# A change to a kernel

A Trainium2 kernel in raw Bass. Each change is traced through the code before it is run; then its result is given, and at the end why.

## The inputs

From the reference program:

~~~python
kernel_name = 'mk_xattn_ffn_d1_seqx_r4_8e1ab7'
~~~

The reference program's inputs, by name, type and shape:

~~~text
x: float32 [64, 256, 256]
ctx_1024: float32 [64, 120, 256]
L0_xattn_Wq: float32 [256, 256]
L0_xattn_bq: float32 [256]
L0_xattn_Wk: float32 [256, 256]
L0_xattn_bk: float32 [256]
L0_xattn_Wv: float32 [256, 256]
L0_xattn_bv: float32 [256]
L0_xattn_ln_gamma: float32 [256]
L0_xattn_ln_beta: float32 [256]
L0_ffn_gate_w: float32 [16, 256]
L0_ffn_expert_w: float32 [16, 256, 256]
L0_ffn_expert_b: float32 [16, 256]
~~~

## The kernel

This version passes the check below. Parts that the changes do not touch are left out, as marked.

~~~python
from contextlib import ExitStack
import concourse.bass as bass
from concourse import mybir
F32 = mybir.dt.float32
BF16 = mybir.dt.bfloat16
I32 = mybir.dt.int32
U32 = mybir.dt.uint32
ALU = mybir.AluOpType
ACT = mybir.ActivationFunctionType
AX_X = mybir.AxisListType.X
P = 128
NB, S, D = 64, 256, 256
SC = 120
NH = 16
E = 16
NT = S // P
KC = D // P
TOK = NB * S
SCALE = (D // NH) ** -0.5
EPS = 1e-5
ROW = D + 4
W_COL, ID_COL = D, D + 2
PAD = P
REGION = TOK + 2 * PAD
TILES = TOK // P + E
SPARE = E // 2 * REGION
ROWS = SPARE + E * P
PAD_ID = TOK
OUT_ROWS = TOK + 2 * E * P
U = 4
LEAD, LOOPS = 8, (NB - 4 - 8) // U
V = 12
PAIRS = V // 2
TRIPS = TILES // V
TAILS = 2 * E // 4
LOG_EXP_SET = 6
class Batch:
    def __init__(self, i, c):
        self.i, self.c = i, c
    def __sub__(self, n):
        return Batch(self.i, self.c - n)
    def __add__(self, n):
        return Batch(self.i, self.c + n)
    def exists(self, low=0):
        return self.i is not None or low <= self.c < NB
    def times(self, k, plus=0):
        n = k * self.c + plus
        return n if self.i is None else self.i * (k * U) + n
    def uses(self, bufs, k):
        n = k * (self.c // bufs + 1)
        return n if self.i is None else self.i * (k * U // bufs) + n
    def buf(self, bufs):
        return self.c % bufs
def settle(eng, passed):
    eng.sem_inc(passed, 1)
def dense_steps(eng, step, low, high):
    for s in range(low, LEAD):
        step(Batch(None, s))
    with eng.Fori(0, LOOPS) as i:
        for j in range(U):
            step(Batch(i, LEAD + j))
    for s in range(LEAD + LOOPS * U, high):
        step(Batch(None, s))
def expert_bodies(eng, body, k, peel_first=False, peel_last=False):
    if peel_first:
        body(k, 0)
    with eng.Fori(int(peel_first), TRIPS - int(peel_last)) as i:
        body(k, i)
    if peel_last:
        body(k, TRIPS - 1)
def load_values(nc, eng, name, source, count, max_val):
    regs = [eng.alloc_register(f"{name}{n}") for n in range(count)]
    def load(at):
        eng.load(regs, source(at))
        return [nc.snap(r, min_val=0, max_val=max_val) for r in regs]
    return load
def build(nc, x, ctx_t, wkv_t, wq_t, gate_t, we_t, bkv, be, bq, gamma, beta, out):
    bins = [nc.dram_tensor(f"bins{k}", [ROWS, ROW], F32, kind="Internal").ap() for k in range(2)]
    bkv_dram = nc.dram_tensor("bkv_dram", [3, 2 * D], BF16, kind="Internal").ap()
    be_dram = nc.dram_tensor("be_dram", [3, E * D], BF16, kind="Internal").ap()
    def parts_as_rows(dram):
        return dram.rearrange("n (p m) -> p n m", p=P)
    with ExitStack() as ctx:
        def sb(name, shape, dt=F32):
            return ctx.enter_context(nc.sbuf_tensor(name, shape, dt))
        def ps(name, shape, dt=F32):
            return ctx.enter_context(nc.psum_tensor(name, shape, dt))
        def sem(name):
            return ctx.enter_context(nc.semaphore(name))
# ... lines 90 to 92 left out
        before = sb("before", [P, P], BF16)
        not_before = sb("not_before", [P, P], BF16)
        head_mask = sb("head_mask", [P, KC, P])
        iota_e = sb("iota_e", [P, E])
# ... lines 97 to 112 left out
        gamma_sb = sb("gamma_sb", [P, D])
# ... lines 114 to 123 left out
        kvm = sb("kvm", [P, KC, P])
        att = sb("att", [P, NT, D])
        scaled = sb("scaled", [P, NT, D])
        x_beta = sb("x_beta", [P, 2, NT, D])
        x1 = sb("x1", [P, 2, NT, D])
        rows = sb("rows", [P, 4, NT, ROW])
        h2_t = sb("h2_t", [P, KC, NT, P])
        st = sb("st", [P, 3, NT, 6])
        mv = sb("mv", [P, 3, 2, NT, 2])
        lnv = sb("lnv", [P, 3, NT])
        rstd = sb("rstd", [P, 3, 2, NT])
        nmr = sb("nmr", [P, 3, NT])
        top = sb("top", [P, NT, 8])
        top_i = sb("top_i", [P, NT, 8], U32)
        top_f = sb("top_f", [P, NT, 2])
        neg_max = sb("neg_max", [P, NT])
        gap = sb("gap", [P, NT])
        exps = sb("exps", [P, NT, E])
        sums = sb("sums", [P, NT])
        exp_gap = sb("exp_gap", [P, NT])
        onehot = sb("onehot", [P, 2, NT, 2, E], BF16)
        picked = sb("picked", [P, NT * 2, E])
        signed_pos = sb("signed_pos", [P, NT * 2])
        pos = sb("pos", [P, 2, NT, 2], I32)
# ... lines 148 to 166 left out
        ps_mg = ps("ps_mg", [P, 512])
        ps_att = ps("ps_att", [P, NT, D])
        ps_h2t = ps("ps_h2t", [P, KC, NT, P])
        ps_rank = ps("ps_rank", [P, 512])
        ktv = ps_mg[:, 0:D]
        logits = ps_mg[:, D:D + NT * E].rearrange("p (t e) -> p t e", e=E)
        rank = ps_rank[:, 0:NT * 2 * E].rearrange("p (t c e) -> p t c e", t=NT, e=E)
# ... lines 174 to 181 left out
        s_passed = [sem(f"passed_by_{n}") for n in ("dve", "pool")]
# ... lines 183 to 192 left out
        s_x1w = [sem(f"x1_written{n}") for n in range(2)]
        s_row = [sem(f"rows_scattered{n}") for n in range(4)]
        s_st = [sem(f"stats{n}_ready") for n in range(3)]
        s_mv = [sem(f"moments{n}_ready") for n in range(3)]
        s_ln = [sem(f"log_var{n}_ready") for n in range(3)]
        s_rstd = [sem(f"rstd{n}_ready") for n in range(3)]
        s_nmr = {0: sem("shift0_ready"), 2: sem("shift2_ready")}
        s_h = sem("h_ready")
# ... lines 201 to 206 left out
        s_pm = sem("ktv_multiplied")
        s_m = sem("ktv_masked")
        s_patt = sem("attention_multiplied")
        s_att = sem("attention_residual_ready")
        s_scaled = sem("scaled_ready")
        s_xb = sem("x_beta_ready")
        s_x1 = sem("x1_ready")
        s_h2 = sem("h2_ready")
# ... lines 215 to 217 left out
        s_top = sem("top_values_ready")
        s_topi = sem("top_indices_ready")
        s_gap = sem("gap_ready")
        s_topf = sem("indices_as_floats")
        s_oh = sem("onehot_ready")
        s_exp = sem("exps_ready")
        s_w0 = sem("first_weight_ready")
        s_w1 = sem("second_weight_ready")
        s_id = sem("ids_advanced")
        s_prk = sem("ranks_ready")
        s_pick = sem("rank_picked")
        s_sum = sem("signed_position_ready")
        s_pos = sem("positions_ready")
# ... lines 231 to 245 left out
        def batch_of(view, b):
            if b.i is None:
                return view[b.c]
            return view[bass.ds(b.times(1), 1)].rearrange("o p a d -> (o p) a d")
        def bin_ends(eng, k, low, high):
            eng.wait_ge(s_pad, 1)
            load = load_values(nc, eng, f"pad{k}_", lambda at: pad_at[0:1, k, low:high], high - low, SPARE - P)
            return {low + n: at for n, at in enumerate(load(0))}
        def fill(eng, k, ends):
            for e, at in ends.items():
                eng.dma_start(bins[k][bass.ds(at, P), :], pad_rows[:, e, :]).then_inc(s_padw[k], 16)
        block = ctx.enter_context(nc.Block())
        @block.sync
        def _(sp):
            def load(b):
                n = b.buf(4)
                if b.i is not None or b.c >= 4:
                    sp.wait_ge(s_xb, (b - 4).times(1, 1))
                    sp.wait_ge(s_h, (b - 4).times(1, 1))
                    sp.wait_ge(s_pkv, (b - 4).times(1, 1))
                sp.dma_start(x_sb[:, n], batch_of(x_v, b)).then_inc(s_x[n], 16)
                sp.dma_start(c_sb[:, n], batch_of(ctx_t, b)).then_inc(s_c[n], 16)
# ... lines 268 to 272 left out
            sp.dma_start(beta_sb[:], beta.partition_broadcast(P)).then_inc(s_w[3], 16)
            sp.dma_start(gamma_sb[:], gamma.partition_broadcast(P)).then_inc(s_w[3], 16)
            sp.dma_start(wg[:], gate_t.rearrange("(c p) n -> p c n", p=P)).then_inc(s_w[3], 16)
            for n in range(1, 4):
# ... lines 277 to 282 left out
            sp.dma_start(be_in[:], be.rearrange("(p n) -> p n", p=P)).then_inc(s_be_in, 16)
            def prepare_experts(step):
                if step == 1:
                    sp.wait_ge(s_split, 10)
# ... lines 287 to 300 left out
                if step in (LEAD - 2, LEAD - 1):
                    sp.wait_ge(s_const, 1)
                    sp.dma_start(bins[step % 2][SPARE:ROWS, :].rearrange("(j p) d -> p j d", p=P),
                                 spare_rows[:]).then_inc(s_init, 16)
            def step(s):
                p = s - 1
                if p.exists():
                    sp.wait_ge(s_x1, p.times(1, 1))
                    sp.dma_start(batch_of(out_v, p), x1[:, p.buf(2)]).then_inc(s_x1w[p.buf(2)], 16)
                nxt = s + 4
                if nxt.exists():
                    load(nxt)
                if s.i is None and s.c < LEAD:
                    prepare_experts(s.c)
            dense_steps(sp, step, 0, NB + 1)
            fill(sp, 0, bin_ends(sp, 0, 0, E // 2))
            for n in range(4):
                sp.wait_ge(s_row[n], 64 * (NB // 4))
            sp.wait_ge(s_init, 16 * (TAILS + 2))
            sp.wait_ge(s_table, 2)
            first_rows = load_values(nc, sp, "first_row", lambda at: table[0:1, 0, at[0], bass.ds(at[1], V)],
                                     V, ROWS - P)
            def load_rows(k, i):
                firsts = first_rows((k, i * V))
                if isinstance(i, int) and i == 0:
                    sp.wait_ge(s_padw[k], E * 16)
                for j in range(PAIRS):
                    if not (isinstance(i, int) and k == 0):
                        sp.wait_ge(s_add[j], i * 32 + 32 * k * TRIPS)
                    for t in range(2):
                        sp.dma_start(row_in[:, 2 * j + t, :],
                                     bins[k][bass.ds(firsts[2 * j + t], P), :]).then_inc(s_in[j], 16)
# ... lines 333 to 336 left out
            for n in range(2):
                sp.wait_ge(s_x1w[n], 16 * (NB // 2))
        @block.gpsimd
        def _(pool):
            steps = [0]
            def done(ins):
                steps[0] += 1
                ins.then_inc(s_step, 1)
                pool.wait_ge(s_step, steps[0])
# ... lines 346 to 354 left out
            G = D // NH
# ... lines 356 to 378 left out
            pool.wait_ge(s_w[3], 48)
            def step(s):
                if s.exists():
                    n = s.buf(2)
                    pool.wait_ge(s_x[s.buf(4)], s.uses(4, 16))
                    if s.i is not None or s.c >= 2:
                        pool.wait_ge(s_x1, (s - 2).times(1, 1))
                    pool.tensor_tensor(x_beta[:, n], x_sb[:, s.buf(4)],
                                       beta_sb[:].unsqueeze(1).to_broadcast([P, NT, D]),
                                       ALU.add).then_inc(s_xb, 1)
                f = s - 3
                if f.exists():
                    pool.wait_ge(s_w1, f.times(1, 1))
                    pool.wait_ge(s_id, f.times(1, 1))
                    pool.wait_ge(s_pos, f.times(1, 1))
                    settle(pool, s_passed[1])
                    for t in range(NT):
                        for k in range(2):
                            pool.indirect_dma_start(
                                out=bins[k], in_=rows[:, f.buf(4), t, :],
                                out_offset=bass.IndirectOffsetOnAxis(ap=pos[:, f.buf(2), t, k:k + 1], axis=0),
                                in_offset=None).then_inc(s_row[f.buf(4)], 16)
            dense_steps(pool, step, 0, NB + 3)
            for n in range(2):
                pool.wait_ge(s_x1w[n], 16 * (NB // 2))
            def add(k, i):
                for j in range(PAIRS):
                    pool.wait_ge(s_y, i * PAIRS + (k * TRIPS * PAIRS + j + 1))
                    settle(pool, s_passed[1])
                    for t in range(2 * j, 2 * j + 2):
                        pool.indirect_dma_start(
                            out=out, in_=y[:, t, :],
                            out_offset=bass.IndirectOffsetOnAxis(
                                ap=row_in[:, t, ID_COL:ID_COL + 1].bitcast(I32), axis=0),
                            in_offset=None, compute_op=ALU.add).then_inc(s_add[j], 16)
            expert_bodies(pool, add, 0)
            for j in range(PAIRS):
# ... lines 416 to 418 left out
        def _(pe):
# ... lines 420 to 422 left out
            def project_kv(s):
                n = s.buf(4)
                pe.wait_ge(s_c[n], s.uses(4, 16))
                if s.i is not None or s.c >= 1:
                    pe.wait_ge(s_kv, (s - 1).times(1, 1))
                elif s.c == 0:
                    pe.wait_ge(s_w[0], 16)
                    pe.wait_ge(s_kvb, 16)
                    pe.wait_ge(s_zero, 3)
                for c in range(KC):
                    pe.matmul(ps_kv[0:SC, :], c_sb[:, n, c, :], wkv[:, c, :], start=(c == 0), stop=False)
                pe.matmul(ps_kv[0:SC, :], ones_bf[:, 0:SC], bkv_rows[:], start=False, stop=True).then_inc(s_pkv, 1)
            def attend(b):
                pe.wait_ge(s_q, b.times(2, 2))
                pe.wait_ge(s_m, b.times(1, 1))
                if b.i is not None or b.c >= 1:
                    pe.wait_ge(s_att, (b - 1).times(1, 1))
                for t in range(NT):
                    for c in range(KC):
                        mm = pe.matmul(ps_att[:, t, c * P:(c + 1) * P], q_t[:, c, t, :], kvm[:, c, :],
                                       start=True, stop=True)
                mm.then_inc(s_patt, 1)
            def transpose_h(b):
                pe.wait_ge(s_h, b.times(1, 1))
                if b.i is not None or b.c >= 1:
                    pe.wait_ge(s_ht, (b - 1).times(1, 1))
                for c in range(KC):
                    for t in range(NT):
                        mm = pe.transpose(ps_ht[:, c, t, :], h[:, b.buf(4), t, c * P:(c + 1) * P], ident[:])
                mm.then_inc(s_pht, 1)
            def multiply_ktv(b):
                pe.wait_ge(s_kv, b.times(1, 1))
                if b.i is not None or b.c >= 3:
                    pe.wait_ge(s_topi, (b - 3).times(1, 1))
                    pe.wait_ge(s_exp, (b - 3).times(1, 1))
                for c in range(KC):
                    mm = pe.matmul(ktv[:, c * P:(c + 1) * P], kv[:, 0, c * P:(c + 1) * P],
                                   kv[:, 1, c * P:(c + 1) * P], start=True, stop=True)
                mm.then_inc(s_pm, 1)
            def project_q(b, dc):
                if dc == 0:
                    if b.i is None and b.c == 0:
                        pe.wait_ge(s_w[2], 32)
                    pe.wait_ge(s_ht, b.times(1, 1))
                if b.i is not None or b.c >= 1:
                    pe.wait_ge(s_q, (b - 1).times(2, dc + 1))
                for c in range(KC):
                    mm = pe.matmul(ps_q[dc][:, 0:S], wq[:, c, dc * P:(dc + 1) * P], h_t[:, c, :, :],
                                   start=(c == 0), stop=(c == KC - 1))
                mm.then_inc(s_pq, 1)
            def transpose_h2(b):
                pe.wait_ge(s_h2, b.times(1, 1))
                if b.i is not None or b.c >= 1:
                    pe.wait_ge(s_h2t, (b - 1).times(1, 1))
                for c in range(KC):
                    for t in range(NT):
                        mm = pe.transpose(ps_h2t[:, c, t, :], rows[:, b.buf(4), t, c * P:(c + 1) * P], ident[:])
                mm.then_inc(s_ph2t, 1)
            def gate(b):
                pe.wait_ge(s_h2t, b.times(1, 1))
                pe.wait_ge(s_m, (b + 2).times(1, 1) if (b + 2).exists() else NB)
                if b.i is None and b.c >= NB - 2:
                    pe.wait_ge(s_topi, b.c)
                    pe.wait_ge(s_exp, b.c)
                elif b.i is None and b.c == 0:
                    pe.wait_ge(s_w[3], 48)
                for t in range(NT):
                    for c in range(KC):
                        mm = pe.matmul(logits[:, t, :], h2_t[:, c, t, :], wg[:, c, :],
                                       start=(c == 0), stop=(c == KC - 1))
                mm.then_inc(s_pg, 1)
            def counted(t, weights, b, of):
                return pe.matmul(rank[:, t, :, :], weights[:], onehot[:, b.buf(2), of, :, :],
                                 start=False, stop=False, skip_group_check=True)
            def close_ranks(b):
                pe.wait_ge(s_pick, b.times(1, 1))
                counted(0, not_before, b, 0)
                counted(0, ones_bf, b, 1)
                return counted(1, not_before, b, 1)
            def rank_tokens(b):
                pe.wait_ge(s_oh, b.times(1, 1))
                if b.i is not None or b.c >= 1:
                    close_ranks(b - 1)
                counted(0, before, b, 0)
                counted(1, ones_bf, b, 0)
                counted(1, before, b, 1).then_inc(s_prk, 1)
            def step(s):
                if (s - 1).exists():
                    attend(s - 1)
                if s.exists():
                    transpose_h(s)
                    project_kv(s)
                    project_q(s, 0)
                if (s - 3).exists():
                    rank_tokens(s - 3)
                if (s - 2).exists():
                    transpose_h2(s - 2)
                if s.exists():
                    multiply_ktv(s)
                    project_q(s, 1)
                if (s - 2).exists():
                    gate(s - 2)
            dense_steps(pe, step, 0, NB + 3)
            close_ranks(Batch(None, NB - 1)).then_inc(s_end, 1)
            pe.wait_ge(s_found, 1)
            for q in range(2):
# ... lines 529 to 532 left out
            def transpose_rows(j, loaded):
                pe.wait_ge(s_in[j], loaded)
                for t in range(2):
                    for c in range(KC):
                        mm = pe.transpose(ps_rt[j % 2][:, t, c, :], row_in[:, 2 * j + t, c * P:(c + 1) * P],
                                          ident[:])
                mm.then_inc(s_prt, 1)
# ... lines 540 to 542 left out
            def multiply(k, i):
                at = offsets((k, i * V))
                for j in range(PAIRS):
                    last = isinstance(i, int) and k == 1 and i == TRIPS - 1 and j == PAIRS - 1
                    if not last:
                        transpose_rows((j + 1) % PAIRS, i * 32 + 32 * (k * TRIPS + 1 + (j + 1) // PAIRS))
                    number = i * PAIRS + (k * TRIPS * PAIRS + j)
                    pe.wait_ge(s_rt, number + 1)
                    if not (isinstance(i, int) and k == 0 and i == 0 and j < 3):
                        pe.wait_ge(s_y, number - 2)
                    for t in range(2):
# ... lines 554 to 566 left out
        def _(act):
            act.add_instruction(mybir.InstLoadActFuncSet(name=nc.get_next_instruction_name(),
                                                         act_func_set_id=LOG_EXP_SET, ins=[], outs=[]))
            act.wait_ge(s_zero, 2)
            def inverse_root(n, b):
                act.wait_ge(s_mv[n], b.times(1, 1))
                act.activation(lnv[:, n, :], mv[:, n, b.buf(2), :, 1], ACT.Ln, bias=eps[:, 0:1]).then_inc(s_ln[n], 1)
                act.wait_ge(s_ln[n], b.times(1, 1))
                act.activation(rstd[:, n, b.buf(2), :], lnv[:, n, :], ACT.Exp, scale=-0.5).then_inc(s_rstd[n], 1)
            def copy_q(b, dc):
                act.wait_ge(s_pq, b.times(2, dc + 1))
                if dc == 0 and (b.i is not None or b.c >= 1):
                    act.wait_ge(s_patt, (b - 1).times(1, 1))
                if b.i is None and b.c == 0:
                    act.wait_ge(s_w[2], 32)
                act.activation(q_t[:, dc, :, :].rearrange("p t n -> p (t n)"), ps_q[dc][:, 0:S], ACT.Identity,
                               bias=bq_sb[:, dc:dc + 1]).then_inc(s_q, 1)
            def gate_exps(b):
                act.wait_ge(s_gap, b.times(1, 1))
                if b.i is not None or b.c >= 1:
                    act.wait_ge(s_w1, (b - 1).times(1, 1))
                for t in range(NT):
                    act.activation(exps[:, t, :], logits[:, t, :], ACT.Exp, bias=neg_max[:, t:t + 1],
                                   accum_out=sums[:, t:t + 1])
                act.activation(exp_gap[:], gap[:], ACT.Exp).then_inc(s_exp, 1)
            def normalise_h2(b):
                act.wait_ge(s_nmr[2], b.times(1, 1))
                if b.i is not None or b.c >= 4:
                    act.wait_ge(s_row[b.buf(4)], (b - 4).uses(4, 64))
                for t in range(NT):
                    a = act.activation(rows[:, b.buf(4), t, 0:D], x1[:, b.buf(2), t, :], ACT.Identity,
                                       bias=nmr[:, 2, t:t + 1], scale=rstd[:, 2, b.buf(2), t:t + 1])
                a.then_inc(s_h2, 1)
            def copy_kv(b):
                act.wait_ge(s_pkv, b.times(1, 1))
                if b.i is not None or b.c >= 1:
                    act.wait_ge(s_pm, (b - 1).times(1, 1))
                act.activation(kv[:].rearrange("p a d -> p (a d)"), ps_kv[0:SC, :], ACT.Copy).then_inc(s_kv, 1)
            def normalise_x(b):
                act.wait_ge(s_nmr[0], b.times(1, 1))
                if b.i is not None or b.c >= 4:
                    act.wait_ge(s_att, (b - 4).times(1, 1))
                    act.wait_ge(s_pht, (b - 4).times(1, 1))
                for t in range(NT):
                    a = act.activation(h[:, b.buf(4), t, :], x_sb[:, b.buf(4), t, :], ACT.Identity,
                                       bias=nmr[:, 0, t:t + 1], scale=rstd[:, 0, b.buf(2), t:t + 1])
                a.then_inc(s_h, 1)
            def copy_h_t(b):
                act.wait_ge(s_pht, b.times(1, 1))
                if b.i is not None or b.c >= 1:
                    act.wait_ge(s_pq, (b - 1).times(2, 2))
                act.activation(h_t[:], ps_ht[:], ACT.Copy).then_inc(s_ht, 1)
            def copy_h2_t(b):
                act.wait_ge(s_ph2t, b.times(1, 1))
                if b.i is not None or b.c >= 1:
                    act.wait_ge(s_pg, (b - 1).times(1, 1))
                act.activation(h2_t[:], ps_h2t[:], ACT.Copy).then_inc(s_h2t, 1)
            def step(s):
                p, b, f, nxt = s - 1, s - 2, s - 3, s + 1
                if b.exists():
                    inverse_root(2, b)
                if f.exists():
                    gate_exps(f)
                if s.exists():
                    copy_h_t(s)
                if nxt.exists():
                    inverse_root(0, nxt)
                if b.exists():
                    normalise_h2(b)
                if s.exists():
                    copy_kv(s)
                    copy_q(s, 0)
                if b.exists():
                    copy_h2_t(b)
                if p.exists():
                    inverse_root(1, p)
                if nxt.exists():
                    normalise_x(nxt)
                if s.exists():
                    copy_q(s, 1)
            dense_steps(act, step, -1, NB + 3)
            fill(act, 0, bin_ends(act, 0, E // 2, E))
            ends1 = bin_ends(act, 1, 0, E)
            def weigh(k, i):
                for j in range(PAIRS):
                    act.wait_ge(s_py, i * PAIRS + (k * TRIPS * PAIRS + j + 1))
                    if not (isinstance(i, int) and k == 0):
                        act.wait_ge(s_add[j], i * 32 + 32 * k * TRIPS)
                    if isinstance(i, int) and k == 0:
                        fill(act, 1, {e: ends1[e] for e in range(j, E, PAIRS)})
                    for t in range(2):
                        a = act.activation(y[:, 2 * j + t, :], ps_y[j % 3][:, t, :], ACT.Relu,
                                           scale=row_in[:, 2 * j + t, W_COL + k:W_COL + k + 1])
                    a.then_inc(s_y, 1)
            for k in range(2):
                expert_bodies(act, weigh, k, peel_first=(k == 0))
        @block.vector
        def _(dve):
            dve.memset(zeros[:], 0.0).then_inc(s_zero, 1)
            dve.memset(eps[:], EPS).then_inc(s_zero, 1)
            dve.memset(bkv_rows[:].bitcast(U32), 0)
            dve.memset(be_rows[:].bitcast(U32), 0).then_inc(s_zero, 1)
            def split(src, rest, part, n):
                dve.tensor_copy(part[:, 0, :], src).then_inc(s_split, 1)
                dve.wait_ge(s_split, n + 1)
                dve.tensor_tensor(rest[:, 0, :], src, part[:, 0, :], ALU.subtract).then_inc(s_split, 1)
                dve.wait_ge(s_split, n + 2)
                dve.tensor_copy(part[:, 1, :], rest[:, 0, :]).then_inc(s_split, 1)
                dve.wait_ge(s_split, n + 3)
                dve.tensor_tensor(rest[:, 1, :], rest[:, 0, :], part[:, 1, :], ALU.subtract).then_inc(s_split, 1)
                dve.wait_ge(s_split, n + 4)
                dve.tensor_copy(part[:, 2, :], rest[:, 1, :]).then_inc(s_split, 1)
            def stats(n, b, src):
                for t in range(NT):
                    i = dve.bn_stats(st[:, n, t, :], src[:, t, :])
                i.then_inc(s_st[n], 1)
            def moments(n, b):
                dve.wait_ge(s_st[n], b.times(1, 1))
                settle(dve, s_passed[0])
                for t in range(NT):
                    i = dve.bn_aggr(mv[:, n, b.buf(2), t, :], st[:, n, t, :])
                i.then_inc(s_mv[n], 1)
            def mean_shift(n, b):
                dve.wait_ge(s_rstd[n], b.times(1, 1))
                dve.scalar_tensor_tensor(out=nmr[:, n, :], in0=mv[:, n, b.buf(2), :, 0], scalar=-1.0,
                                         in1=rstd[:, n, b.buf(2), :], op0=ALU.mult,
                                         op1=ALU.mult).then_inc(s_nmr[n], 1)
            def step(s):
                p, b, f, nxt = s - 1, s - 2, s - 3, s + 1
                if b.exists():
                    dve.wait_ge(s_x1, b.times(1, 1))
                    stats(2, b, x1[:, b.buf(2)])
                if f.exists():
                    dve.wait_ge(s_pg, f.times(1, 1))
                    settle(dve, s_passed[0])
                    for t in range(NT):
                        i = dve.max(top[:, t, :], logits[:, t, :])
                    i.then_inc(s_top, 1)
                if b.exists():
                    moments(2, b)
                if f.exists():
                    dve.wait_ge(s_top, f.times(1, 1))
                    settle(dve, s_passed[0])
                    for t in range(NT):
                        i = dve.max_index(top_i[:, t, :], top[:, t, :], logits[:, t, :])
                    i.then_inc(s_topi, 1)
                    dve.tensor_scalar(neg_max[:], top[:, :, 0], -1.0, None, ALU.mult)
                    dve.tensor_tensor(gap[:], top[:, :, 1], top[:, :, 0], ALU.subtract).then_inc(s_gap, 1)
                if nxt.exists():
                    dve.wait_ge(s_x[nxt.buf(4)], nxt.uses(4, 16))
                    if nxt.i is not None or nxt.c >= 1:
                        dve.wait_ge(s_mv[0], (nxt - 1).times(1, 1))
                    stats(0, nxt, x_sb[:, nxt.buf(4)])
                if f.exists():
                    dve.wait_ge(s_topi, f.times(1, 1))
                    dve.tensor_copy(top_f[:], top_i[:, :, 0:2]).then_inc(s_topf, 1)
                if nxt.exists():
                    moments(0, nxt)
                if b.exists():
                    mean_shift(2, b)
                if f.exists():
                    dve.wait_ge(s_topf, f.times(1, 1))
                    dve.tensor_tensor(onehot[:, f.buf(2)].rearrange("p t c e -> p (t c) e"),
                                      iota_e[:].unsqueeze(1).to_broadcast([P, NT * 2, E]),
                                      top_f[:].rearrange("p t c -> p (t c)").unsqueeze(2)
                                      .to_broadcast([P, NT * 2, E]), ALU.is_equal).then_inc(s_oh, 1)
                if f.exists():
                    dve.wait_ge(s_exp, f.times(1, 1))
                    dve.reciprocal(rows[:, f.buf(4), :, W_COL], sums[:]).then_inc(s_w0, 1)
                    ids = rows[:, f.buf(4), :, ID_COL].bitcast(I32)
                    if f.i is not None or f.c >= 4:
                        dve.tensor_scalar(ids, ids, 4 * S, None, ALU.add).then_inc(s_id, 1)
                    else:
                        dve.sem_inc(s_id, 1)
                if p.exists():
                    dve.wait_ge(s_patt, p.times(1, 1))
                    dve.wait_ge(s_h, p.times(1, 1))
                    dve.tensor_tensor(att[:], ps_att[:], h[:, p.buf(4)], ALU.add).then_inc(s_att, 1)
                if f.exists():
                    dve.wait_ge(s_w0, f.times(1, 1))
                    dve.tensor_tensor(rows[:, f.buf(4), :, W_COL + 1], rows[:, f.buf(4), :, W_COL], exp_gap[:],
                                      ALU.mult).then_inc(s_w1, 1)
                if p.exists():
                    dve.wait_ge(s_att, p.times(1, 1))
                    stats(1, p, att)
                if nxt.exists():
                    mean_shift(0, nxt)
                if p.exists():
                    moments(1, p)
                if p.exists():
                    dve.wait_ge(s_mv[1], p.times(1, 1))
                    for t in range(NT):
                        i = dve.scalar_tensor_tensor(out=scaled[:, t, :], in0=att[:, t, :],
                                                     scalar=mv[:, 1, p.buf(2), t, 0:1], in1=gamma_sb[:],
                                                     op0=ALU.subtract, op1=ALU.mult)
                    i.then_inc(s_scaled, 1)
                if s.exists():
                    dve.wait_ge(s_pm, s.times(1, 1))
                    if s.i is not None or s.c >= 1:
                        dve.wait_ge(s_patt, (s - 1).times(1, 1))
                    dve.tensor_tensor(kvm[:].rearrange("p c n -> p (c n)"), ktv,
                                      head_mask[:].rearrange("p c n -> p (c n)"), ALU.mult).then_inc(s_m, 1)
                if f.exists():
                    dve.wait_ge(s_prk, f.times(1, 1))
                    dve.tensor_tensor(picked[:], rank.rearrange("p t c e -> p (t c) e"),
                                      onehot[:, f.buf(2)].rearrange("p t c e -> p (t c) e"),
                                      ALU.mult).then_inc(s_pick, 1)
                if p.exists():
                    dve.wait_ge(s_scaled, p.times(1, 1))
                    dve.wait_ge(s_rstd[1], p.times(1, 1))
                    dve.wait_ge(s_xb, p.times(1, 1))
                    if p.i is not None or p.c >= 2:
                        dve.wait_ge(s_h2, (p - 2).times(1, 1))
                        dve.wait_ge(s_x1w[p.buf(2)], (p - 2).uses(2, 16))
                    for t in range(NT):
                        i = dve.scalar_tensor_tensor(out=x1[:, p.buf(2), t, :], in0=scaled[:, t, :],
                                                     scalar=rstd[:, 1, p.buf(2), t:t + 1],
                                                     in1=x_beta[:, p.buf(2), t, :], op0=ALU.mult, op1=ALU.add)
                    i.then_inc(s_x1, 1)
                if f.exists():
                    dve.wait_ge(s_pick, f.times(1, 1))
                    dve.tensor_reduce(signed_pos[:], picked[:], AX_X, ALU.add).then_inc(s_sum, 1)
                    dve.wait_ge(s_sum, f.times(1, 1))
                    if f.i is not None or f.c >= 2:
                        dve.wait_ge(s_row[(f - 2).buf(4)], (f - 2).uses(4, 64))
                    dve.scalar_tensor_tensor(out=pos[:, f.buf(2)].rearrange("p t c -> p (t c)"),
                                             in0=signed_pos[:], scalar=-1.0, in1=signed_pos[:],
                                             op0=ALU.mult, op1=ALU.max).then_inc(s_pos, 1)
            dve.wait_ge(s_w[1], 16)
            split(bkv_in[:], bkv_rest, bkv_part, 0)
            dve.wait_ge(s_be_in, 16)
            split(be_in[:], be_rest, be_part, 5)
            dve.wait_ge(s_const, 1)
            dve.wait_ge(s_w[3], 48)
            dense_steps(dve, step, -1, NB + 3)
            steps = [0]
            def done(ins):
                steps[0] += 1
                ins.then_inc(s_tab, 1)
                dve.wait_ge(s_tab, steps[0])
            base0 = bin_base[:, 0]
            dve.wait_ge(s_end, 1)
            done(dve.tensor_copy(ends[:], rank[:, 0]))
            pairs = ends[:].rearrange("p c (r o) -> p c r o", o=2)
            pad_pairs = pad_at[:].rearrange("p c (r o) -> p c r o", o=2)
            dve.tensor_copy(pad_pairs[:, :, :, 0], pairs[:, :, :, 0])
            dve.tensor_scalar(pad_pairs[:, :, :, 1], pairs[:, :, :, 1], -1.0, float(1 - P), ALU.mult,
                              ALU.add).then_inc(s_pad, 1)
            done(dve.tensor_tensor(counts[:], ends[:], base0, ALU.subtract))
            done(dve.tensor_scalar(cnt_i[:], counts[:], float(P - 1), None, ALU.add))
            done(dve.tensor_scalar(tiles_i[:], cnt_i[:], P.bit_length() - 1, None, ALU.logical_shift_right))
            done(dve.tensor_copy(tiles_f[:], tiles_i[:]))
            done(dve.tensor_copy(scan[:, 0], tiles_f[:]))
            a, d = 0, 1
            while d < E:
                done(dve.tensor_copy(scan[:, 1 - a, :, 0:d], scan[:, a, :, 0:d]))
                done(dve.tensor_tensor(scan[:, 1 - a, :, d:E], scan[:, a, :, d:E], scan[:, a, :, 0:E - d],
                                       ALU.add))
                a, d = 1 - a, 2 * d
            upto = scan[:, a]
            before_e = scan[:, 1 - a]
            done(dve.tensor_tensor(before_e, upto, tiles_f[:], ALU.subtract))
            sh = shift[:, :, 0:E].rearrange("p c (r o) -> p c r o", o=2)
            bp = base0.rearrange("p c (r o) -> p c r o", o=2)
            tp = tiles_f[:].rearrange("p c (r o) -> p c r o", o=2)
            done(dve.tensor_copy(sh[:, :, :, 0], bp[:, :, :, 0]))
            for k in range(2):
                done(dve.scalar_tensor_tensor(out=sh[:, k, :, 1], in0=tp[:, k, :, 1], scalar=float(P),
                                              in1=bp[:, k, :, 1], op0=ALU.mult, op1=ALU.add))
            done(dve.tensor_scalar(sh[:, :, :, 1], sh[:, :, :, 1], -1.0, 1.0, ALU.mult, ALU.add))
            done(dve.scalar_tensor_tensor(out=shift[:, :, 0:E], in0=before_e, scalar=-float(P),
                                          in1=shift[:, :, 0:E], op0=ALU.mult, op1=ALU.add))
            done(dve.tensor_scalar(shift[:, :, E], upto[:, :, E - 1], -float(P), float(SPARE), ALU.mult, ALU.add))
            done(dve.tensor_tensor(delta[:], shift[:, :, 1:E + 1], shift[:, :, 0:E], ALU.subtract))
            for k in range(2):
                done(dve.tensor_tensor(reached[:, k], tile_no[:].unsqueeze(2).to_broadcast([P, 2, E]),
                                       upto[:, k].unsqueeze(1).to_broadcast([P, 2, E]), ALU.is_ge))
                done(dve.tensor_tensor(reached_d[:, k], reached[:, k],
                                       delta[:, k].unsqueeze(1).to_broadcast([P, 2, E]), ALU.mult))
                done(dve.tensor_reduce(found[:, 0, k, :], reached_d[:, k], AX_X, ALU.add))
                done(dve.tensor_reduce(found[:, 1, k, :], reached[:, k], AX_X, ALU.add))
                done(dve.tensor_scalar(found[:, 0, k, :], found[:, 0, k, :], shift[:, k, 0:1], None, ALU.add))
                done(dve.scalar_tensor_tensor(out=found[:, 0, k, :], in0=tile_no[:], scalar=float(P),
                                              in1=found[:, 0, k, :], op0=ALU.mult, op1=ALU.add))
            dve.tensor_scalar(found[:, 1], found[:, 1], float(E - 1), float(D), ALU.min,
                              ALU.mult).then_inc(s_found, 1)
            dve.wait_ge(s_tt, 1)
            for q in range(2):
                dve.tensor_copy(table[:, q].rearrange("o c t -> o (c t)"),
                                ps_table[q][0:1, 0:4 * P]).then_inc(s_table, 1)
            def copy_rows(k, i):
                for j in range(PAIRS):
                    number = i * PAIRS + (k * TRIPS * PAIRS + j)
                    dve.wait_ge(s_prt, number + 1)
                    if not (isinstance(i, int) and k == 0 and j < 2):
                        dve.wait_ge(s_py, number - 1)
                    dve.tensor_copy(row_t[:, j % 2], ps_rt[j % 2][:]).then_inc(s_rt, 1)
            for k in range(2):
                expert_bodies(dve, copy_rows, k, peel_first=(k == 0))
def kernel(**inputs):
# ... lines 867 to 871 left out
    arrays = {
        "x": c(g["x"].reshape(TOK, D)),
        "ctx_t": c(g["ctx_1024"].transpose(0, 2, 1).reshape(NB, KC, P, SC).transpose(0, 2, 1, 3)),
        "wkv_t": c(np.concatenate([g["Wk"].T, g["Wv"].T], axis=1)),
        "wq_t": c(g["Wq"].T),
# ... lines 877 to 885 left out
    args = [nc.dram_tensor(f"in_{n}", a.shape, mybir.dt.from_np(a.dtype), kind="ExternalInput").ap()
            for n, a in arrays.items()]
    out = nc.dram_tensor("out_rows", (OUT_ROWS, D), F32, kind="ExternalOutput").ap()
    build(nc, *args, out)
    r = run_bass_kernel_spmd(nc, [{f"in_{n}": a for n, a in arrays.items()}], core_ids=[0])
    return r.results[0]["out_rows"][0:TOK].reshape(NB, S, D)
~~~

## The check

Each version is built for the chip and then run in the instruction-level simulator with its race detector on. The run must end, and the outputs must be finite and agree with the reference within bounds. A version can fail by a data race, a semaphore race, a deadlock, NaN or inf, wrong values, a read of memory that it has not written, or a refusal by the build. The simulator fills memory that was never written with NaN and refuses most reads of bytes that still belong to an earlier tile.

## Change 1, to the kernel above

~~~diff
--- before.py
+++ after.py
@@ -625,25 +625,26 @@
                 p, b, f, nxt = s - 1, s - 2, s - 3, s + 1
                 if b.exists():
                     inverse_root(2, b)
-                if f.exists():
-                    gate_exps(f)
                 if s.exists():
                     copy_h_t(s)
-                if nxt.exists():
-                    inverse_root(0, nxt)
+                if f.exists():
+                    gate_exps(f)
                 if b.exists():
                     normalise_h2(b)
                 if s.exists():
                     copy_kv(s)
+                if nxt.exists():
+                    inverse_root(0, nxt)
+                if s.exists():
                     copy_q(s, 0)
                 if b.exists():
                     copy_h2_t(b)
                 if p.exists():
                     inverse_root(1, p)
+                if s.exists():
+                    copy_q(s, 1)
                 if nxt.exists():
                     normalise_x(nxt)
-                if s.exists():
-                    copy_q(s, 1)
             dense_steps(act, step, -1, NB + 3)
             fill(act, 0, bin_ends(act, 0, E // 2, E))
             ends1 = bin_ends(act, 1, 0, E)
@@ -681,8 +682,6 @@
                     i = dve.bn_stats(st[:, n, t, :], src[:, t, :])
                 i.then_inc(s_st[n], 1)
             def moments(n, b):
-                dve.wait_ge(s_st[n], b.times(1, 1))
-                settle(dve, s_passed[0])
                 for t in range(NT):
                     i = dve.bn_aggr(mv[:, n, b.buf(2), t, :], st[:, n, t, :])
                 i.then_inc(s_mv[n], 1)
@@ -691,114 +690,156 @@
                 dve.scalar_tensor_tensor(out=nmr[:, n, :], in0=mv[:, n, b.buf(2), :, 0], scalar=-1.0,
                                          in1=rstd[:, n, b.buf(2), :], op0=ALU.mult,
                                          op1=ALU.mult).then_inc(s_nmr[n], 1)
+            def place(b):
+                dve.wait_ge(s_sum, b.times(1, 1))
+                if b.i is not None or b.c >= 2:
+                    dve.wait_ge(s_row[(b - 2).buf(4)], (b - 2).uses(4, 64))
+                dve.scalar_tensor_tensor(out=pos[:, b.buf(2)].rearrange("p t c -> p (t c)"),
+                                         in0=signed_pos[:], scalar=-1.0, in1=signed_pos[:],
+                                         op0=ALU.mult, op1=ALU.max).then_inc(s_pos, 1)
+            def advance_ids(b):
+                ids = rows[:, b.buf(4), :, ID_COL].bitcast(I32)
+                if b.i is not None or b.c >= 4:
+                    dve.wait_ge(s_row[b.buf(4)], (b - 4).uses(4, 64))
+                    dve.tensor_scalar(ids, ids, 4 * S, None, ALU.add).then_inc(s_id, 1)
+                else:
+                    dve.sem_inc(s_id, 1)
+            def top_values(b):
+                for t in range(NT):
+                    i = dve.max(top[:, t, :], logits[:, t, :])
+                i.then_inc(s_top, 1)
+            def score_gaps(b):
+                dve.wait_ge(s_top, b.times(1, 1))
+                dve.tensor_scalar(neg_max[:], top[:, :, 0], -1.0, None, ALU.mult)
+                dve.tensor_tensor(gap[:], top[:, :, 1], top[:, :, 0], ALU.subtract).then_inc(s_gap, 1)
+            def top_indices(b):
+                for t in range(NT):
+                    i = dve.max_index(top_i[:, t, :], top[:, t, :], logits[:, t, :])
+                i.then_inc(s_topi, 1)
+            def indices_as_floats(b):
+                dve.wait_ge(s_topi, b.times(1, 1))
+                dve.tensor_copy(top_f[:], top_i[:, :, 0:2]).then_inc(s_topf, 1)
+            def mark_experts(b):
+                dve.wait_ge(s_topf, b.times(1, 1))
+                dve.tensor_tensor(onehot[:, b.buf(2)].rearrange("p t c e -> p (t c) e"),
+                                  iota_e[:].unsqueeze(1).to_broadcast([P, NT * 2, E]),
+                                  top_f[:].rearrange("p t c -> p (t c)").unsqueeze(2)
+                                  .to_broadcast([P, NT * 2, E]), ALU.is_equal).then_inc(s_oh, 1)
+            def first_weights(b):
+                dve.wait_ge(s_exp, b.times(1, 1))
+                dve.reciprocal(rows[:, b.buf(4), :, W_COL], sums[:]).then_inc(s_w0, 1)
+            def second_weights(b):
+                dve.wait_ge(s_w0, b.times(1, 1))
+                dve.tensor_tensor(rows[:, b.buf(4), :, W_COL + 1], rows[:, b.buf(4), :, W_COL], exp_gap[:],
+                                  ALU.mult).then_inc(s_w1, 1)
+            def pick_ranks(b):
+                dve.wait_ge(s_prk, b.times(1, 1))
+                dve.tensor_tensor(picked[:], rank.rearrange("p t c e -> p (t c) e"),
+                                  onehot[:, b.buf(2)].rearrange("p t c e -> p (t c) e"),
+                                  ALU.mult).then_inc(s_pick, 1)
+            def sum_ranks(b):
+                dve.wait_ge(s_pick, b.times(1, 1))
+                dve.tensor_reduce(signed_pos[:], picked[:], AX_X, ALU.add).then_inc(s_sum, 1)
+            def add_attention(b):
+                dve.wait_ge(s_patt, b.times(1, 1))
+                dve.wait_ge(s_h, b.times(1, 1))
+                dve.tensor_tensor(att[:], ps_att[:], h[:, b.buf(4)], ALU.add).then_inc(s_att, 1)
+            def mask_ktv(b):
+                dve.wait_ge(s_pm, b.times(1, 1))
+                if b.i is not None or b.c >= 1:
+                    dve.wait_ge(s_patt, (b - 1).times(1, 1))
+                dve.tensor_tensor(kvm[:].rearrange("p c n -> p (c n)"), ktv,
+                                  head_mask[:].rearrange("p c n -> p (c n)"), ALU.mult).then_inc(s_m, 1)
+            def scale(b):
+                dve.wait_ge(s_mv[1], b.times(1, 1))
+                for t in range(NT):
+                    i = dve.scalar_tensor_tensor(out=scaled[:, t, :], in0=att[:, t, :],
+                                                 scalar=mv[:, 1, b.buf(2), t, 0:1], in1=gamma_sb[:],
+                                                 op0=ALU.subtract, op1=ALU.mult)
+                i.then_inc(s_scaled, 1)
+            def finish_x1(b):
+                dve.wait_ge(s_scaled, b.times(1, 1))
+                dve.wait_ge(s_rstd[1], b.times(1, 1))
+                dve.wait_ge(s_xb, b.times(1, 1))
+                if b.i is not None or b.c >= 2:
+                    dve.wait_ge(s_h2, (b - 2).times(1, 1))
+                    dve.wait_ge(s_x1w[b.buf(2)], (b - 2).uses(2, 16))
+                for t in range(NT):
+                    i = dve.scalar_tensor_tensor(out=x1[:, b.buf(2), t, :], in0=scaled[:, t, :],
+                                                 scalar=rstd[:, 1, b.buf(2), t:t + 1],
+                                                 in1=x_beta[:, b.buf(2), t, :], op0=ALU.mult, op1=ALU.add)
+                i.then_inc(s_x1, 1)
             def step(s):
-                p, b, f, nxt = s - 1, s - 2, s - 3, s + 1
+                p, b, f, g, nxt = s - 1, s - 2, s - 3, s - 4, s + 1
                 if b.exists():
                     dve.wait_ge(s_x1, b.times(1, 1))
                     stats(2, b, x1[:, b.buf(2)])
-                if f.exists():
+                if g.exists():
+                    place(g)
+                if f.exists():
+                    advance_ids(f)
                     dve.wait_ge(s_pg, f.times(1, 1))
+                if b.exists():
+                    dve.wait_ge(s_st[2], b.times(1, 1))
+                if b.exists() or f.exists():
                     settle(dve, s_passed[0])
-                    for t in range(NT):
-                        i = dve.max(top[:, t, :], logits[:, t, :])
-                    i.then_inc(s_top, 1)
                 if b.exists():
                     moments(2, b)
                 if f.exists():
-                    dve.wait_ge(s_top, f.times(1, 1))
-                    settle(dve, s_passed[0])
-                    for t in range(NT):
-                        i = dve.max_index(top_i[:, t, :], top[:, t, :], logits[:, t, :])
-                    i.then_inc(s_topi, 1)
-                    dve.tensor_scalar(neg_max[:], top[:, :, 0], -1.0, None, ALU.mult)
-                    dve.tensor_tensor(gap[:], top[:, :, 1], top[:, :, 0], ALU.subtract).then_inc(s_gap, 1)
+                    top_values(f)
                 if nxt.exists():
                     dve.wait_ge(s_x[nxt.buf(4)], nxt.uses(4, 16))
                     if nxt.i is not None or nxt.c >= 1:
                         dve.wait_ge(s_mv[0], (nxt - 1).times(1, 1))
                     stats(0, nxt, x_sb[:, nxt.buf(4)])
-                if f.exists():
-                    dve.wait_ge(s_topi, f.times(1, 1))
-                    dve.tensor_copy(top_f[:], top_i[:, :, 0:2]).then_inc(s_topf, 1)
+                if b.exists():
+                    mean_shift(2, b)
+                if f.exists():
+                    score_gaps(f)
+                    dve.wait_ge(s_top, f.times(1, 1))
+                if nxt.exists():
+                    dve.wait_ge(s_st[0], nxt.times(1, 1))
+                if nxt.exists() or f.exists():
+                    settle(dve, s_passed[0])
+                if f.exists():
+                    top_indices(f)
                 if nxt.exists():
                     moments(0, nxt)
-                if b.exists():
-                    mean_shift(2, b)
-                if f.exists():
-                    dve.wait_ge(s_topf, f.times(1, 1))
-                    dve.tensor_tensor(onehot[:, f.buf(2)].rearrange("p t c e -> p (t c) e"),
-                                      iota_e[:].unsqueeze(1).to_broadcast([P, NT * 2, E]),
-                                      top_f[:].rearrange("p t c -> p (t c)").unsqueeze(2)
-                                      .to_broadcast([P, NT * 2, E]), ALU.is_equal).then_inc(s_oh, 1)
-                if f.exists():
-                    dve.wait_ge(s_exp, f.times(1, 1))
-                    dve.reciprocal(rows[:, f.buf(4), :, W_COL], sums[:]).then_inc(s_w0, 1)
-                    ids = rows[:, f.buf(4), :, ID_COL].bitcast(I32)
-                    if f.i is not None or f.c >= 4:
-                        dve.tensor_scalar(ids, ids, 4 * S, None, ALU.add).then_inc(s_id, 1)
-                    else:
-                        dve.sem_inc(s_id, 1)
+                if f.exists():
+                    indices_as_floats(f)
                 if p.exists():
-                    dve.wait_ge(s_patt, p.times(1, 1))
-                    dve.wait_ge(s_h, p.times(1, 1))
-                    dve.tensor_tensor(att[:], ps_att[:], h[:, p.buf(4)], ALU.add).then_inc(s_att, 1)
-                if f.exists():
-                    dve.wait_ge(s_w0, f.times(1, 1))
-                    dve.tensor_tensor(rows[:, f.buf(4), :, W_COL + 1], rows[:, f.buf(4), :, W_COL], exp_gap[:],
-                                      ALU.mult).then_inc(s_w1, 1)
+                    add_attention(p)
+                if f.exists():
+                    mark_experts(f)
+                    first_weights(f)
                 if p.exists():
                     dve.wait_ge(s_att, p.times(1, 1))
                     stats(1, p, att)
+                if f.exists():
+                    second_weights(f)
+                if p.exists():
+                    dve.wait_ge(s_st[1], p.times(1, 1))
+                    settle(dve, s_passed[0])
+                    moments(1, p)
+                if f.exists():
+                    pick_ranks(f)
+                if p.exists():
+                    scale(p)
+                if s.exists():
+                    mask_ktv(s)
+                if f.exists():
+                    sum_ranks(f)
                 if nxt.exists():
                     mean_shift(0, nxt)
                 if p.exists():
-                    moments(1, p)
-                if p.exists():
-                    dve.wait_ge(s_mv[1], p.times(1, 1))
-                    for t in range(NT):
-                        i = dve.scalar_tensor_tensor(out=scaled[:, t, :], in0=att[:, t, :],
-                                                     scalar=mv[:, 1, p.buf(2), t, 0:1], in1=gamma_sb[:],
-                                                     op0=ALU.subtract, op1=ALU.mult)
-                    i.then_inc(s_scaled, 1)
-                if s.exists():
-                    dve.wait_ge(s_pm, s.times(1, 1))
-                    if s.i is not None or s.c >= 1:
-                        dve.wait_ge(s_patt, (s - 1).times(1, 1))
-                    dve.tensor_tensor(kvm[:].rearrange("p c n -> p (c n)"), ktv,
-                                      head_mask[:].rearrange("p c n -> p (c n)"), ALU.mult).then_inc(s_m, 1)
-                if f.exists():
-                    dve.wait_ge(s_prk, f.times(1, 1))
-                    dve.tensor_tensor(picked[:], rank.rearrange("p t c e -> p (t c) e"),
-                                      onehot[:, f.buf(2)].rearrange("p t c e -> p (t c) e"),
-                                      ALU.mult).then_inc(s_pick, 1)
-                if p.exists():
-                    dve.wait_ge(s_scaled, p.times(1, 1))
-                    dve.wait_ge(s_rstd[1], p.times(1, 1))
-                    dve.wait_ge(s_xb, p.times(1, 1))
-                    if p.i is not None or p.c >= 2:
-                        dve.wait_ge(s_h2, (p - 2).times(1, 1))
-                        dve.wait_ge(s_x1w[p.buf(2)], (p - 2).uses(2, 16))
-                    for t in range(NT):
-                        i = dve.scalar_tensor_tensor(out=x1[:, p.buf(2), t, :], in0=scaled[:, t, :],
-                                                     scalar=rstd[:, 1, p.buf(2), t:t + 1],
-                                                     in1=x_beta[:, p.buf(2), t, :], op0=ALU.mult, op1=ALU.add)
-                    i.then_inc(s_x1, 1)
-                if f.exists():
-                    dve.wait_ge(s_pick, f.times(1, 1))
-                    dve.tensor_reduce(signed_pos[:], picked[:], AX_X, ALU.add).then_inc(s_sum, 1)
-                    dve.wait_ge(s_sum, f.times(1, 1))
-                    if f.i is not None or f.c >= 2:
-                        dve.wait_ge(s_row[(f - 2).buf(4)], (f - 2).uses(4, 64))
-                    dve.scalar_tensor_tensor(out=pos[:, f.buf(2)].rearrange("p t c -> p (t c)"),
-                                             in0=signed_pos[:], scalar=-1.0, in1=signed_pos[:],
-                                             op0=ALU.mult, op1=ALU.max).then_inc(s_pos, 1)
+                    finish_x1(p)
             dve.wait_ge(s_w[1], 16)
             split(bkv_in[:], bkv_rest, bkv_part, 0)
             dve.wait_ge(s_be_in, 16)
             split(be_in[:], be_rest, be_part, 5)
             dve.wait_ge(s_const, 1)
             dve.wait_ge(s_w[3], 48)
-            dense_steps(dve, step, -1, NB + 3)
+            dense_steps(dve, step, -1, NB + 4)
             steps = [0]
             def done(ins):
                 steps[0] += 1
~~~

### Trace

**1. The diff, hunk by hunk.**
- ACT `step`: `copy_h_t(s)` moves before `gate_exps(f)`, `inverse_root(0, nxt)` moves after `copy_kv(s)`, and `copy_q(s, 1)` moves before `normalise_x(nxt)`.
- `moments` loses `wait_ge(s_st[n])` and `settle`, which move to its callers.
- New DVE helpers hold the old instructions. `place` (`pos`, `s_pos`) now runs for g = s-4. `advance_ids` gains a wait on `s_row`. `score_gaps` (`neg_max`, `gap`, `s_gap`) is split from `top_indices` (`top_i`, `s_topi`) and precedes it.
- DVE `step` is reordered with merged settles.
- The DVE range becomes -1 to NB+4.

**2. Waits removed from `moments`.** Call n=2 follows `wait_ge(s_st[2], b+1)` and a settle. Call n=0 follows `wait_ge(s_st[0], nxt+1)` and a settle. Call n=1 follows `wait_ge(s_st[1], p+1)` and a settle. At s=-1 only nxt=0 exists, so the wait is for 1, which the second `bn_stats` supplies. All three reads of `st` are covered.

**3. Does `place` one step later break `pos` or `signed_pos`?** At s=4, g=0: `wait_ge(s_sum, 1)` was met by step 3's `sum_ranks(0)`. The next write of `signed_pos` is `sum_ranks(1)`, later in step 4 and behind waits on later DVE results, such as `s_top`. For g=2, `s_row[0]` must reach 64, the four scatters of batch 0. In the loop, s has c=8: g-2 has c=2, giving `s_row[2]` ≥ 64+64i. Batch g+2 cannot add to that semaphore before its own `s_pos`, so no foreign increment can satisfy the wait. The last step, s=NB+3=67, has g=63 and produces the 64th `s_pos`. Pool's last scatter waits for 64.

**4. `advance_ids(f)` moved before the `s_pg` and `s_exp` waits.** It rewrites `ID_COL` of `rows[f % 4]`, which the scatters of f-4 read. At f=4 the new wait is `s_row[0]` ≥ 64. At f=5 in the loop (c=5, i=0) it is `s_row[1]` ≥ 64. Thus the previous scatter has landed. For f<4 only `sem_inc(s_id)` runs. The later writes to `W_COL` inherit the same wait.

**5. Can the new orders deadlock?** Take a middle step s=20.
- PE starts with `attend(19)`, whose `s_q`, `s_m` and `s_att` come from step 19. It then transposes h(20) and projects.
- ACT `copy_h_t(20)` needs that transpose and `s_pq` of 19, both available.
- DVE `place(16)` needs scatter 14. Pool's issue of scatter 16 follows `place(16)`, and x_beta(19), needed by `finish_x1(19)`, was issued before it.
- ACT `gate_exps(17)` needs `s_gap`=18, made before any DVE wait on `s_exp`.
- PE `rank_tokens(17)` needs `s_oh`=18, produced after `add_attention(19)`, whose product exists.
- ACT `inverse_root(0,21)` needs `moments(0,21)`, earlier on DVE than `first_weights(17)`.
- `copy_q(20,1)` needs PE past `multiply_ktv(20)`, which needs `s_kv`=21 and `s_exp`=18, both from earlier ACT work.
- `normalise_x(21)` needs `mean_shift(0,21)`, which follows `mask_ktv(20)`. PE supplies `s_pm`=21 without needing h(21).
- `gate(18)` needs `s_m`=21, and its `h2_t` is copied before `copy_q(20,1)`.
No cycle appears. At s=0 the missing b, f and g blocks leave only shorter chains; at s=66 only f=63 and g=62 remain, and their inputs exist.

**6. SBUF reuse.** `nmr[2]` is rewritten after `s_rstd[2]` of batch b, which ACT raises after `normalise_h2(b-1)`. `nmr[0]` is rewritten after `s_rstd[0]` of nxt, behind `normalise_x(nxt-1)` on ACT, a strict FIFO by the Trainium skill's page "ScalarE/VectorE queue" statement in the PSUM notes. `neg_max` and `gap` are rewritten one step after DVE waited for `s_exp` of f-1. `sums` is guarded by `s_w1` of f-1. `onehot[f % 2]` is rewritten after `pick_ranks(f-1)` waited for `s_prk`, which follows `close_ranks(f-2)`. `picked` is rewritten after `place(f-1)` waited for `s_sum`. `att` and `scaled` are separated by `s_scaled` and `s_x1`.

**7. The bank `ps_mg`.** `ps("ps_mg", [P, 512])` is fp32: 2048 bytes, one bank, holding `ktv` and `logits`. PE against readers: `multiply_ktv(s)` waits for both `s_topi` and `s_exp` of s-3, and `gate(b)` waits for `s_m` of b+2, or of NB at the end together with the two others. Those pairs stay ordered.

**8. Do ACT and DVE now read that bank together?** Before: `max_index` for both t, then `neg_max`, then `gap...then_inc(s_gap, 1)`. Since DVE is FIFO, ACT's `act.wait_ge(s_gap, ...)` began its `logits` reads after both `max_index` reads. Now `score_gaps(f)` raises `s_gap` first. DVE then waits only for `s_top`, its own semaphore, and `s_st[0]`, settles and runs `i = dve.max_index(top_i[:, t, :], top[:, t, :], logits[:, t, :])`. Nothing there waits for `s_exp`.
At f=0, step 3: `s_gap` becomes 1. ACT, having finished `copy_h_t(3)`, issues `act.activation(exps[:, t, :], logits[:, t, :], ACT.Exp, ...)`. DVE issues `max_index` on the same columns and all four quadrants. No semaphore runs from `s_topi` to `gate_exps` or from `s_exp` to `top_indices`. The first DVE wait for `s_exp` is in `first_weights(f)`, afterwards. The moved `copy_h_t(s)` may delay ACT, but it does not wait for `s_topi` of f.

**9. What that pair means.** As data, both are reads, so bytes would not change by ordinary ordering rules. The Trainium skill's page on PSUM, however, counts ScalarE-read with VectorE-read on one bank and quadrant as a collision that raises an error and returns wrong data, same or different columns. Every batch creates such an unordered pair. Other PSUM tensors (`ps_att`, `ps_rank` DVE; `ps_kv`, `ps_q`, `ps_ht`, `ps_h2t` ACT) have one reading engine each in the dense phase.

**10. Operands and omitted lines.** All instructions keep their old operands and memories, so no new legality question arises. The omitted parts of `kernel`, `multiply` and `prepare_experts` are not needed for this finding.

**11. Weighing.** Deadlock, reuse and loop bounds close. The remaining fault is the unordered ACT/DVE access to bank `ps_mg`, opened when `s_gap` was moved ahead of `max_index`. A bank conflict is the forecast failure, with doubt only because both accesses are reads and a checker could ignore read pairs.

Verdict before the run: it fails with a data race (chance of passing: 45 in 100).

### Result

The version failed with a data race.

~~~text
PsumBankConflict: PSUM bank conflict (core 0): Activation READ(ps_mg) and the earlier DVE READ(ps_mg) both use PSUM bank 4, partitions 0-31, and nothing orders them: the earlier instruction is DVE instruction #73 and engine Activation is only synchronized with DVE instructions through #71.
Prior Instruction I-4373 : DVE MaxIndex out=[dt.uint32@top_i_set+8:[[16, 128], [1, 8]]] in=[dt.float32@top_set+8:[[16, 128], [1, 8]], dt.float32@ps_mg_set+272:[[512, 128], [1, 16]]]  update:S[top_indices_ready]++1
Current Instruction I-3350 : ACT Activation wait:S[gap_ready]>=1 out=[dt.float32@exps_set:[[32, 128], [1, 16]], dt.float32@sums_set:[[2, 128], [1, 1]]] in=[dt.float32@ps_mg_set+256:[[512, 128], [1, 16]], dt.float32@neg_max_set:[[2, 128], [1, 1]], 1, 0] func=ActivationFunctionType.Exp 
~~~

## Trying a fix

Step 8 found it: DVE instruction #73 is `max_index` for t=1, while ACT's first `gate_exps` read is synchronized only through #71, the `gap` write behind `S[gap_ready]>=1`. ACT must wait for `s_topi`; waiting there keeps the new DVE order.

~~~diff
--- before.py
+++ after.py
@@ -584,4 +584,5 @@
             def gate_exps(b):
                 act.wait_ge(s_gap, b.times(1, 1))
+                act.wait_ge(s_topi, b.times(1, 1))
                 if b.i is not None or b.c >= 1:
                     act.wait_ge(s_w1, (b - 1).times(1, 1))
~~~

Both `max_index` reads now precede every `logits` read by ACT, and `first_weights(f)` still orders `mask_ktv(s)` after those reads. The new risk is a deadlock, but DVE reaches `top_indices(f)` needing from this ACT step only `inverse_root(2, b)`, which stands before `gate_exps(f)`. The count is one per batch, matching `times(1, 1)`. A second fault hidden among the many reordered steps remains possible, though the buffers and banks checked stay ordered. Chance of passing: 88 in 100.

The patched version passed the check.

The run confirms that the `s_topi` wait closes the conflict and adds no deadlock in the simulator; the patched version was not run on a chip. It is a cure. It gives up the overlap of `gate_exps(f)` with `top_indices(f)`, so the early `s_gap` no longer releases ACT by itself. "Every `logits` read by ACT" holds for reads of the same batch.

## Why change 1 failed

The rule comes from the Trainium skill's page on PSUM: two engines must not access one bank and quadrant at once, reads against reads included, and different columns do not help.

Before the change, DVE's program order put both `max_index` reads ahead of the `gap` instruction, so the wait for `s_gap` also kept ACT off the bank.

A chip would be harmed when the reads overlap. The PSUM page measured ScalarE-read with VectorE-read raising `PSUM_COLLISION` (status 1004) and mostly returning wrong data. This kernel was not run on a chip.

The trace in hindsight. Step 8 decided it, and its case at f=0 fits the message. Recounted: `s_row[2]` ≥ 64+64i for `place` at c=8, `s_row[1]` ≥ 64 for `advance_ids` at f=5, `s_m`=21 for `gate(18)`, and g=63 at step 67 all hold.

The result settles the doubt in step 11: the checker does count a pair of reads. The patched version shows that the rest of the reordering (merged settles, late `place`, early `advance_ids`) passes in the simulator together with the added wait; it settles nothing about a chip. The finding used no left-out lines, and the trace named no second fault.

To carry over. When a semaphore increment is moved ahead of PSUM reads or writes on its own engine, check whether another engine's wait on it was what kept the two engines off that bank. Where nothing orders two engines on one bank and one 32-partition quadrant, count read against read, and different columns, as conflicts too.
